# Semaphore accounting for the low halves of the split GRU inputs, shared between the Pool and Vector engines

A Trainium2 kernel in raw Bass, reviewed for correctness before it was run.

## The reference

~~~python
import numpy as np
import jax
import jax.numpy as jnp
def _softmax(x, axis=-1):
    return jax.nn.softmax(x, axis=axis)
def _gelu(x):
    return jax.nn.gelu(x, approximate=True)
def _silu(x):
    return jax.nn.silu(x)
def _sigmoid(x):
    return jax.nn.sigmoid(x)
def _layernorm(x, axis=-1, eps=1e-05):
    m = jnp.mean(x, axis=axis, keepdims=True)
    v = jnp.var(x, axis=axis, keepdims=True)
    return (x - m) / jnp.sqrt(v + eps)
def _scatter_add(tgt, idx, src, axis=0):
    return tgt.at[idx].add(src)
def _segment_sum(src, seg, n):
    return jax.ops.segment_sum(src, seg, n)
kernel_name = 'mk_adaln_ffn_d1_seqx_r8_eb8bde'
def setup_inputs(seed: int=0):
    np.random.seed(seed)
    _w = jnp.asarray
    def _rec_inputs():
        import jax
        import jax.numpy as jnp
        _rk = jax.random.key(seed)
        x = -1.394e-06 + 0.9999 * jax.random.normal(jax.random.fold_in(_rk, 1), (128, 32, 256), jnp.float32)
        _lenS = 32 - jax.random.randint(jax.random.fold_in(_rk, 7), (128,), 0, max(1, 32 // 4) + 1, jnp.int32)
        _lenS2 = 32 - jax.random.randint(jax.random.fold_in(_rk, 8), (128,), 0, max(1, 32 // 4) + 1, jnp.int32)
        cond_2048 = -0.00499425 + 1.0058 * jax.random.normal(jax.random.fold_in(_rk, 11), (128, 256), jnp.float32)
        return (x, cond_2048)
    x, cond_2048 = _rec_inputs()
    def _L0_cond_setup():
        import jax, jax.numpy as jnp
        import numpy as np
        B, T, D = (16, 128, 256)
        key = jax.random.key(seed)
        k0, k1, k2, k3 = jax.random.split(key, 4)
        scale = 1.0 / np.sqrt(D)
        return {'initial_state': jax.random.normal(k0, (B, D), jnp.float32), 'inputs': jax.random.normal(k1, (B, T, D), jnp.float32), 'W_ih': jax.random.normal(k2, (D, 3 * D), jnp.float32) * scale, 'W_hh': jax.random.normal(k3, (D, 3 * D), jnp.float32) * scale, 'b_ih': jnp.zeros((3 * D,), jnp.float32), 'b_hh': jnp.zeros((3 * D,), jnp.float32)}
    _L0_cond_all = _L0_cond_setup()
    _L0_cond_in = {k: v for k, v in _L0_cond_all.items() if k in ('W_ih', 'W_hh', 'b_ih', 'b_hh')}
    del _L0_cond_all
    def _L0_ffn_setup():
        import jax, jax.numpy as jnp
        import numpy as np
        GROUP_SIZE = 64
        def ternary_quant(w_fp32, g=GROUP_SIZE):
            w = w_fp32.astype(jnp.bfloat16)
            w_g = w.reshape(-1, g)
            scale = jnp.clip(jnp.mean(jnp.abs(w_g), axis=-1, keepdims=True), 1e-08, None)
            q = jnp.clip(jnp.round(w_g / scale), -1, 1)
            w_hat = (q * scale).reshape(w.shape)
            return w + jax.lax.stop_gradient(w_hat - w)
        def rms_norm(x):
            eps = jnp.finfo(x.dtype).eps.astype(jnp.float32)
            xf = x.astype(jnp.float32)
            inv = jax.lax.rsqrt(jnp.mean(xf * xf, axis=-1, keepdims=True) + eps)
            return (xf * inv).astype(x.dtype)
        key = jax.random.key(seed)
        k1, k2, k3 = jax.random.split(key, 3)
        B, S, D = (2, 256, 256)
        H = 4 * D
        x = jax.random.normal(k1, (B, S, D), dtype=jnp.float32).astype(jnp.bfloat16)
        w_gate_up = jax.random.normal(k2, (2 * H, D), dtype=jnp.float32) * 0.02
        w_proj = jax.random.normal(k3, (D, H), dtype=jnp.float32) * 0.02
        return {'x': x, 'w_gate_up': w_gate_up, 'w_proj': w_proj}
    _L0_ffn_all = _L0_ffn_setup()
    _L0_ffn_in = {k: v for k, v in _L0_ffn_all.items() if k in ('w_gate_up', 'w_proj')}
    del _L0_ffn_all
    return {'x': x, 'cond_2048': cond_2048, 'L0_cond_W_ih': _L0_cond_in['W_ih'], 'L0_cond_W_hh': _L0_cond_in['W_hh'], 'L0_cond_b_ih': _L0_cond_in['b_ih'], 'L0_cond_b_hh': _L0_cond_in['b_hh'], 'L0_ffn_w_gate_up': _L0_ffn_in['w_gate_up'], 'L0_ffn_w_proj': _L0_ffn_in['w_proj']}
def reference(x, cond_2048, L0_cond_W_ih, L0_cond_W_hh, L0_cond_b_ih, L0_cond_b_hh, L0_ffn_w_gate_up, L0_ffn_w_proj):
    import jax
    import jax.numpy as jnp
    def _L0_cond_ref(initial_state, inputs, W_ih, W_hh, b_ih, b_hh):
        import jax, jax.numpy as jnp
        import numpy as np
        B, T, D = (16, 128, 256)
        def cell(h, x):
            gi = x @ W_ih + b_ih
            gh = h @ W_hh + b_hh
            i_r, i_z, i_n = jnp.split(gi, 3, axis=-1)
            h_r, h_z, h_n = jnp.split(gh, 3, axis=-1)
            r = jax.nn.sigmoid(i_r + h_r)
            z = jax.nn.sigmoid(i_z + h_z)
            n = jnp.tanh(i_n + r * h_n)
            h_new = (1.0 - z) * n + z * h
            return (h_new, h_new)
        xs = jnp.swapaxes(inputs, 0, 1)
        _, hs = jax.lax.scan(cell, initial_state, xs)
        return jnp.swapaxes(hs, 0, 1)
    def _L0_ffn_ref(x, w_gate_up, w_proj):
        import jax, jax.numpy as jnp
        import numpy as np
        GROUP_SIZE = 64
        def ternary_quant(w_fp32, g=GROUP_SIZE):
            w = w_fp32.astype(jnp.bfloat16)
            w_g = w.reshape(-1, g)
            scale = jnp.clip(jnp.mean(jnp.abs(w_g), axis=-1, keepdims=True), 1e-08, None)
            q = jnp.clip(jnp.round(w_g / scale), -1, 1)
            w_hat = (q * scale).reshape(w.shape)
            return w + jax.lax.stop_gradient(w_hat - w)
        def rms_norm(x):
            eps = jnp.finfo(x.dtype).eps.astype(jnp.float32)
            xf = x.astype(jnp.float32)
            inv = jax.lax.rsqrt(jnp.mean(xf * xf, axis=-1, keepdims=True) + eps)
            return (xf * inv).astype(x.dtype)
        wq_gu = ternary_quant(w_gate_up)
        gu = jnp.einsum('bsd,hd->bsh', x, wq_gu)
        gate, up = jnp.split(gu, 2, axis=-1)
        h = jax.nn.silu(gate) * up
        hn = rms_norm(h)
        wq_p = ternary_quant(w_proj)
        return jnp.einsum('bsh,dh->bsd', hn, wq_p)
    x = x + _L0_ffn_ref(_L0_cond_ref(cond_2048, x, L0_cond_W_ih, L0_cond_W_hh, L0_cond_b_ih, L0_cond_b_hh), L0_ffn_w_gate_up, L0_ffn_w_proj)
    return x
_drawn_inputs = setup_inputs
def setup_inputs(seed=0):
    import zlib
    import numpy as np
    out = dict(_drawn_inputs(seed))
    spreads = {'L0_cond_b_ih': (0.0, 0.1), 'L0_cond_b_hh': (0.0, 0.1)}
    factors = {}
    for name, (base, spread) in spreads.items():
        noise = np.random.default_rng([zlib.crc32(name.encode()), seed]).standard_normal(out[name].shape)
        drawn = base * np.exp(spread * noise) if base else spread * noise
        out[name] = jnp.asarray(drawn.astype(out[name].dtype))
    for name, factor in factors.items():
        out[name] = (out[name] * factor).astype(out[name].dtype)
    return out
~~~

## The kernel before

This version failed with a semaphore race:

~~~text
SemaphoreRace: Pool (I-109) increments semaphore 149:x_lo from 2 to 3 and is not ordered after PE (I-1702)'s wait for it >= 2, which can be met by DVE (I-909) (incremented it to 2) and also by this update: on hardware the wait may pass after either.
~~~

~~~python
from contextlib import ExitStack
import concourse.bass as bass
from concourse import mybir
ALU = mybir.AluOpType
ACT = mybir.ActivationFunctionType
F32 = mybir.dt.float32
F32R = mybir.dt.float32r
BF16 = mybir.dt.bfloat16
P = 128
KD = 2
GS = 4
QG = 64
EPS = 2.0 ** -23
RING = 4
PE_BEFORE = [["C6", "G0", "in", "C7", "S"], ["G2", "U2", "in", "D0"],
             ["G4", "U4", "in", "D2"], ["G6", "U6", "in", "G7", "D4", "U7"]]
PE_AFTER = [["U0", "n", "G1", "U1"], ["n", "G3", "U3", "D1"], ["n", "G5", "U5", "D3"], ["n", "D5"]]
PE_LAST = [["G6", "U6", "G7", "U7"], ["D4", "D5"]]
PE_ALONE = ["G0", "C6", "U0", "G1", "C7", "U1", "S", "G2", "U2", "G3", "U3", "G4", "D0", "D1", "U4", "D2", "G5",
            "U5", "D3", "G6", "U6", "D4", "G7", "U7", "D5", "D6", "T6", "T7", "D7"]
def f32(ap):
    return ap.bitcast(F32)
def gru_ffn(nc, x, x_t, cond, cond_t, w_ih, w_hh, b_ih, b_hh, w_gate_up_t, w_proj_t, out):
    B, T, D = x.shape
    H = w_proj_t.shape[0]
    HT = H // P
    NG = T // GS
    G3 = 3 * D
    assert B == P and D == KD * P and HT == 8 and w_gate_up_t.shape[1] == 2 * H and GS == 4
    with ExitStack() as ctx:
        def sb(name, shape, dt=F32):
            return ctx.enter_context(nc.sbuf_tensor(name, shape, dt))
        def psum(name, shape):
            return ctx.enter_context(nc.psum_tensor(name, shape, F32))
        def sem(name):
            return ctx.enter_context(nc.semaphore(name))
        ps_rz = psum("ps_rz", [P, 512])
        ps_n = psum("ps_n", [P, 512])
        ps_gate = psum("ps_gate", [P, 2, 512])
        ps_up = psum("ps_up", [P, 512])
        ps_out = psum("ps_out", [P, GS, D])
        ps_hT = psum("ps_hT", [P, KD, P])
        x_all = sb("x_all", [P, T, D])
        xT_all = sb("xT_all", [P, KD, T, P])
        cT = sb("cT", [P, KD, P])
        xT_hi = sb("xT_hi", [P, 2, KD, P], F32R)
        xT_lo = sb("xT_lo", [P, 2, KD, P], F32R)
        wi_hi = sb("wi_hi", [P, KD, G3], F32R)
        wi_lo = sb("wi_lo", [P, KD, G3], F32R)
        wh_hi = sb("wh_hi", [P, KD, G3], F32R)
        wh_lo = sb("wh_lo", [P, KD, G3], F32R)
        b_row = sb("b_row", [1, 2, G3])
        ones_row = sb("ones_row", [1, P])
        bias = sb("bias", [P, 2, 512])
        ident = sb("ident", [P, P])
        ones = sb("ones", [P, 1])
        table = sb("table", [P, 1])
        rz = sb("rz", [P, 2 * D])
        r_hn = sb("r_hn", [P, D])
        n_pre = sb("n_pre", [P, D])
        n_act = sb("n_act", [P, D])
        omz = sb("omz", [P, D])
        zh = sb("zh", [P, D])
        omz_n = sb("omz_n", [P, D])
        h_nat = sb("h_nat", [P, 2, D])
        new_hi = sb("new_hi", [P, KD, GS - 1, P], F32R)
        new_lo = sb("new_lo", [P, KD, GS - 1, P], F32R)
        grp_hi = sb("grp_hi", [P, KD, GS, P], F32R)
        grp_lo = sb("grp_lo", [P, KD, GS, P], F32R)
        wguT = sb("wguT", [P, KD, 2 * H], F32R)
        wpT = sb("wpT", [P, HT, D], F32R)
        q_abs = sb("q_abs", [P, 4, 512], BF16)
        q_sign = sb("q_sign", [P, 4, 512], BF16)
        q_mean = sb("q_mean", [P, 2, 512], BF16)
        q_scale = sb("q_scale", [P, 2, 512], BF16)
        q_keep = sb("q_keep", [P, 2, 512], BF16)
        q_sk = sb("q_sk", [P, 2, 512], BF16)
        q_ones = sb("q_ones", [P, P], BF16)
        work = sb("work", [P, 8, 512])
        sg, gsg, hid, hid_sq = (work[:, 2 * i:2 * i + 2, :] for i in range(4))
        hid_hi = sb("hid_hi", [P, RING, 512], F32R)
        hid_lo = sb("hid_lo", [P, RING, 512], F32R)
        sq_sum = sb("sq_sum", [P, 512])
        ms = sb("ms", [P, GS])
        inv = sb("inv", [P, GS])
        minus_half = sb("minus_half", [P, GS])
        o_st = sb("o_st", [P, GS, D])
        wi, wh = (work[:, 4 * i:4 * i + 3, :].rearrange("p j c -> p (j c)")
                  .rearrange("p (k n) -> p k n", k=KD) for i in range(2))
        raw = x_all[:].rearrange("p t d -> p (t d)")
        wgu = raw[:, 0:KD * 2 * H].rearrange("p (k n) -> p k n", k=KD)
        wpj = raw[:, KD * 2 * H:KD * 2 * H + HT * D].rearrange("p (j d) -> p j d", j=HT)
        q_diff, q_mag = (o_st[:, 2 * i:2 * i + 2, :].rearrange("p a c -> p (a c)").bitcast(BF16)
                         .rearrange("p (a c) -> p a c", a=2) for i in range(2))
        ld_x0, ld_x1, ld_xr, ld_x, ld_c, ld_cT, ld_b = (
            sem(n) for n in ("ld_x0", "ld_x1", "ld_xr", "ld_x", "ld_c", "ld_cT", "ld_b"))
        ld_wi, ld_wh = ([sem(f"{n}{k}") for k in range(KD)] for n in ("ld_wi", "ld_wh"))
        ld_w = [sem(f"ld_w{i}") for i in range(5)]
        zeroed, consts = sem("zeroed"), sem("consts")
        wi_hi_ok, wi_ok, wh_hi_ok, wh_ok = sem("wi_hi_ok"), sem("wi_ok"), sem("wh_hi_ok"), sem("wh_ok")
        b_sum_ok, biased = sem("b_sum_ok"), sem("biased")
        q_sum = sem("q_sum")
        q_abs_ok, q_sign_ok, q_mean_ok = sem("q_abs_ok"), sem("q_sign_ok"), sem("q_mean_ok")
        q_scale_ok, q_keep_ok, q_sk_ok, q_w_ok = (sem(n) for n in
                                                  ("q_scale_ok", "q_keep_ok", "q_sk_ok", "q_w_ok"))
        q_diff_ok, q_mag_ok = sem("q_diff_ok"), sem("q_mag_ok")
        rz_sum, n_sum, hT = sem("rz_sum"), sem("n_sum"), sem("hT")
        rz_ok, n_ok, h_hi, x_hi = (sem(n) for n in ("rz_ok", "n_ok", "h_hi", "x_hi"))
        rz_seed, n_seed = sem("rz_seed"), sem("n_seed")
        r_hn_ok, n_pre_ok, zh_ok, omz_n_ok, h_ok, h_lo, x_lo = (
            sem(n) for n in ("r_hn_ok", "n_pre_ok", "zh_ok", "omz_n_ok", "h_ok", "h_lo", "x_lo"))
        grp_hi_ok, grp_lo_ok = sem("grp_hi_ok"), sem("grp_lo_ok")
        gate, up = sem("gate"), sem("up")
        sg_ok, hid_hi_ok, hid_sq_ok = sem("sg_ok"), sem("hid_hi_ok"), sem("hid_sq_ok")
        gsg_ok, hid_ok, hid_lo_ok = sem("gsg_ok"), sem("hid_ok"), sem("hid_lo_ok")
        sq_added, sq_last = sem("sq_added"), sem("sq_last")
        down, sq_tok, ms_ok, inv_ok, o_half, o_ok, stored = (
            sem(n) for n in ("down", "sq_tok", "ms_ok", "inv_ok", "o_half", "o_ok", "stored"))
        def up_bank(G, j):
            free = isinstance(G, int) and (G == NG - 1 and j % 2 or G == NG - 2 and j == HT - 1)
            return ps_rz if free else ps_up
        def sq_bank(G):
            return ps_n[:, 0:GS] if isinstance(G, int) and G >= NG - 2 else ps_gate[:, 1, 0:GS]
        def state(hi_lo, s):
            new, grp = (new_hi, grp_hi) if hi_lo == "hi" else (new_lo, grp_lo)
            return new[:, :, s, :] if s < GS - 1 else grp[:, :, s, :]
        units = [("gu", k, r) for r in (0, HT) for k in range(KD)]
        units += [("gu", k, r) for r in (4, HT + 4) for k in range(KD)]
        units += [("pj", 0, j) for j in range(0, HT, 2)]
        NU = len(units)
        row_tiles = (0, HT, 4, HT + 4)
        FIRST_LATE = 10
        def prepared(g, s, first):
            u = first + 2 * (GS * g + s) if isinstance(g, int) else NU
            return (u, u + 1) if 0 <= u < NU else ()
        def started(g, s):
            return prepared(g, s, 2)
        def summed(g, s):
            return prepared(g, s, 0)
        def finished(g, s):
            return prepared(g, s, -2)
        def q_sum_bank(u):
            i = 2 * (u % 2)
            return ps_out[:, i:i + 2, :].rearrange("p a d -> p (a d)")
        def unit_part(u, gate_up, proj):
            kind, k, r = units[u]
            if kind == "gu":
                return gate_up[:, k, r * P:(r + 4) * P]
            return proj[:, r:r + 2, :].rearrange("p j d -> p (j d)")
        block = ctx.enter_context(nc.Block())
        @block.sync
        def _(sp):
            gu = w_gate_up_t.rearrange("(k p) n -> p k n", p=P)
            xt = x_t.rearrange("(k p) t b -> p k t b", p=P)
            def load_gate_up(i):
                cols = slice(row_tiles[i] * P, (row_tiles[i] + 4) * P)
                sp.dma_start(wgu[:, :, cols], gu[:, :, cols]).then_inc(ld_w[i], 16)
            for i, b in enumerate((b_ih, b_hh)):
                sp.dma_start(b_row[:, i, :], b.rearrange("(o n) -> o n", o=1)).then_inc(ld_b, 16)
            sp.dma_start(xT_all[:, :, 0:2, :], xt[:, :, 0:2, :]).then_inc(ld_x0, 16)
            for k in range(KD):
                sp.dma_start(wi[:, k], w_ih[k * P:(k + 1) * P, :]).then_inc(ld_wi[k], 16)
            sp.dma_start(cT[:], cond_t.rearrange("(k p) b -> p k b", p=P)).then_inc(ld_cT, 16)
            for k in range(KD):
                sp.dma_start(wh[:, k], w_hh[k * P:(k + 1) * P, :]).then_inc(ld_wh[k], 16)
            sp.dma_start(h_nat[:, 1, :], cond).then_inc(ld_c, 16)
            load_gate_up(0)
            sp.dma_start(xT_all[:, :, 2:2 * GS, :], xt[:, :, 2:2 * GS, :]).then_inc(ld_x1, 16)
            for i in range(1, 4):
                load_gate_up(i)
            sp.dma_start(wpj, w_proj_t.rearrange("(j p) d -> p j d", p=P)).then_inc(ld_w[4], 16)
            sp.dma_start(xT_all[:, :, 2 * GS:T, :], xt[:, :, 2 * GS:T, :]).then_inc(ld_xr, 16)
            sp.wait_ge(q_sign_ok, NU)
            sp.dma_start(x_all[:], x).then_inc(ld_x, 16)
            def store(G):
                sp.wait_ge(o_ok, G + 1)
                sp.dma_start(out[:, bass.ts(G, GS), :], o_st[:]).then_inc(stored, 16)
            with sp.Fori(0, NG - 1) as G:
                store(G)
            for s, written in ((0, o_half), (2, o_ok)):
                sp.wait_ge(written, 1 if s == 0 else NG)
                sp.dma_start(out[:, T - GS + s:T - GS + s + 2, :], o_st[:, s:s + 2, :]).then_inc(stored, 16)
            sp.wait_ge(stored, 16 * (NG + 1))
        @block.gpsimd
        def _(pool):
            nc.gpsimd.memset(ones_row[:], 1.0).then_inc(consts, 1)
            pool.wait_ge(consts, 1)
            nc.gpsimd.memset(q_ones[:], 0.0).then_inc(zeroed, 1)
            nc.gpsimd.memset(ident[:], 0.0).then_inc(zeroed, 1)
            nc.gpsimd.memset(ones[:], 1.0).then_inc(consts, 1)
            nc.gpsimd.memset(minus_half[:], -0.5).then_inc(consts, 1)
            pool.wait_ge(zeroed, 2)
            nc.gpsimd.affine_select(out=ident[:], in_=ident[:], compare_op=ALU.not_equal, fill=1.0,
                                    base=0, pattern=[[-1, P]], channel_multiplier=1).then_inc(consts, 1)
            for h in range(P // QG):
                pool.wait_ge(consts, 4 + h)
                block_ones = q_ones[h * QG:(h + 1) * QG, h * QG:(h + 1) * QG]
                nc.gpsimd.memset(block_ones, 1.0).then_inc(consts, 1)
            def straight_through(u):
                if u == 0:
                    pool.wait_ge(consts, 6)
                b = u % 2
                pool.wait_ge(q_scale_ok, u + 1)
                if u >= 2:
                    pool.wait_ge(q_w_ok, u - 1)
                nc.gpsimd.tensor_tensor(q_diff[:, b], q_scale[:, b], q_abs[:, u % 4],
                                        ALU.subtract).then_inc(q_diff_ok, 1)
                pool.wait_ge(q_diff_ok, u + 1)
                nc.gpsimd.tensor_tensor(q_mag[:, b], q_abs[:, u % 4], q_diff[:, b],
                                        ALU.add).then_inc(q_mag_ok, 1)
            for s in range(GS + 1):
                if s < GS:
                    pool.wait_ge(x_hi, s + 3)
                    nc.gpsimd.tensor_tensor(xT_lo[:, s % 2], xT_all[:, :, s + 2, :], f32(xT_hi[:, s % 2]),
                                            ALU.subtract).then_inc(x_lo, 1)
                straight_through(2 * s)
                straight_through(2 * s + 1)
            def tile(G, j):
                n = 8 * G + j
                pool.wait_ge(hid_hi_ok, n + 1)
                nc.gpsimd.tensor_tensor(hid_lo[:, j % RING], hid[:, j % 2], f32(hid_hi[:, j % RING]),
                                        ALU.subtract).then_inc(hid_lo_ok, 1)
                if j:
                    pool.wait_ge(hid_sq_ok, n + 1)
                    if j > 1:
                        pool.wait_ge(sq_added, 7 * G + j - 1)
                    nc.gpsimd.tensor_tensor(sq_sum[:], sq_sum[:], hid_sq[:, j % 2],
                                            ALU.add).then_inc(sq_added, 1)
            def finish(G):
                pool.wait_ge(ms_ok, G + 1)
                nc.gpsimd.tensor_tensor(inv[:], ms[:], minus_half[:], ALU.pow).then_inc(inv_ok, 1)
            def iteration(g, carry):
                alone = isinstance(g, int) and g == NG
                if carry:
                    tile(g - 2, 7)
                    if not alone:
                        finish(g - 2)
                for j in range(HT - 1):
                    tile(g - 1, j)
                    if alone and j == 0:
                        finish(g - 2)
                    if isinstance(g, int) and g == 1 and j == 1:
                        for u in range(FIRST_LATE, NU):
                            straight_through(u)
            iteration(1, False)
            with pool.Fori(2, NG) as g:
                iteration(g, True)
            iteration(NG, True)
            finish(NG - 1)
        @block.scalar
        def _(act):
            def rz_gates(t):
                act.wait_ge(rz_sum, t + 1)
                nc.scalar.activation(rz[:], ps_rz[:], ACT.Sigmoid).then_inc(rz_ok, 1)
            def seed_rz(t):
                act.wait_ge(rz_ok, t)
                nc.scalar.copy(ps_rz[:], bias[:, 0, :]).then_inc(rz_seed, 1)
            def seed_n(t):
                act.wait_ge(n_pre_ok, t)
                nc.scalar.copy(ps_n[:], bias[:, 1, :]).then_inc(n_seed, 1)
            def n_gate(t):
                act.wait_ge(n_pre_ok, t + 1)
                nc.scalar.activation(n_act[:], n_pre[:], ACT.Tanh).then_inc(n_ok, 1)
            def state_hi(t, s):
                act.wait_ge(hT, t + 1)
                nc.scalar.copy(state("hi", s), ps_hT[:]).then_inc(h_hi, 1)
            def input_hi(t, b):
                nc.scalar.copy(xT_hi[:, b], xT_all[:, :, t, :]).then_inc(x_hi, 1)
            def silu_part(G, j):
                act.wait_ge(gate, 8 * G + j + 1)
                nc.scalar.activation(sg[:, j % 2], ps_gate[:, j % 2], ACT.Sigmoid).then_inc(sg_ok, 1)
            def hidden_parts(G, j):
                act.wait_ge(hid_ok, 8 * G + j + 1)
                nc.scalar.copy(hid_hi[:, j % RING], hid[:, j % 2]).then_inc(hid_hi_ok, 1)
                if j == 0:
                    if not (isinstance(G, int) and G == 0):
                        act.wait_ge(sq_tok, G)
                    nc.scalar.activation(sq_sum[:], hid[:, 0], ACT.Square).then_inc(hid_sq_ok, 1)
                    return
                if j >= 3:
                    act.wait_ge(sq_added, 7 * G + j - 2)
                elif not (isinstance(G, int) and G == 0):
                    act.wait_ge(sq_added, 7 * G)
                nc.scalar.activation(hid_sq[:, j % 2], hid[:, j % 2], ACT.Square).then_inc(hid_sq_ok, 1)
            def q_abs_of(u):
                kind, _, r = units[u]
                act.wait_ge(ld_w[row_tiles.index(r) if kind == "gu" else 4], 16)
                if u >= 4:
                    act.wait_ge(q_mag_ok, u - 3)
                    act.wait_ge(q_keep_ok, u - 3)
                nc.scalar.activation(q_abs[:, u % 4], unit_part(u, wgu, wpj), ACT.Abs).then_inc(q_abs_ok, 1)
            def q_signs(u):
                if u >= 4:
                    act.wait_ge(q_sk_ok, u - 3)
                nc.scalar.activation(q_sign[:, u % 4], unit_part(u, wgu, wpj), ACT.Sign).then_inc(q_sign_ok, 1)
            def q_means(u):
                b = u % 2
                act.wait_ge(q_sum, u + 1)
                if u >= 2:
                    act.wait_ge(q_scale_ok, u - 1)
                nc.scalar.activation(q_mean[:, b], q_sum_bank(u), ACT.Copy,
                                     scale=1.0 / QG).then_inc(q_mean_ok, 1)
            act.wait_ge(consts, 2)
            nc.scalar.activation(table[:], ones[:], ACT.Sigmoid)
            act.wait_ge(ld_x0, 16)
            input_hi(0, 0)
            for k in range(KD):
                act.wait_ge(ld_wi[k], 16)
                nc.scalar.copy(wi_hi[:, k], wi[:, k]).then_inc(wi_hi_ok, 1)
            act.wait_ge(biased, 1)
            nc.scalar.copy(bias[:, 1, :], ps_n[:]).then_inc(n_seed, 1)
            act.wait_ge(biased, 2)
            nc.scalar.copy(bias[:, 0, :], ps_rz[:]).then_inc(rz_seed, 1)
            act.wait_ge(ld_cT, 16)
            nc.scalar.copy(state("hi", GS - 1), cT[:]).then_inc(h_hi, 1)
            for k in range(KD):
                act.wait_ge(ld_wh[k], 16)
                nc.scalar.copy(wh_hi[:, k], wh[:, k]).then_inc(wh_hi_ok, 1)
            input_hi(1, 1)
            q_abs_of(0)
            q_abs_of(1)
            q_signs(0)
            q_signs(1)
            def iteration(g, ffn, carry):
                for s in range(GS):
                    t = GS * g + s
                    last = isinstance(g, int) and g == NG - 1
                    if carry and s == 0:
                        hidden_parts(g - 2, 7)
                    rz_gates(t)
                    if isinstance(g, int) and g == 0 and s == 0:
                        act.wait_ge(ld_x1, 16)
                    if isinstance(g, int) and g == 1 and s == 2:
                        act.wait_ge(ld_xr, 16)
                    if not (last and s == 3):
                        seed_rz(t + 1)
                    if not (last and s >= 2):
                        input_hi(t + 2, s % 2)
                    if ffn:
                        for u in summed(g, s):
                            q_means(u)
                    n_gate(t)
                    if not (last and s == 3):
                        seed_n(t + 1)
                    if ffn and s == 3:
                        silu_part(g - 1, 6)
                    if ffn and s:
                        hidden_parts(g - 1, 2 * s - 1)
                    if not ffn:
                        for u in summed(g, s):
                            q_means(u)
                    if ffn:
                        silu_part(g - 1, 7 if s == 3 else 2 * s)
                    state_hi(t, s)
                    if s == 3:
                        nc.scalar.copy(grp_hi[:, :, 0:3, :], f32(new_hi[:])).then_inc(grp_hi_ok, 1)
                    for u in started(g, s):
                        q_abs_of(u)
                    if ffn:
                        hidden_parts(g - 1, 2 * s)
                        if s < 3:
                            silu_part(g - 1, 2 * s + 1)
                    for u in started(g, s):
                        q_signs(u)
            iteration(0, False, False)
            iteration(1, True, False)
            with act.Fori(2, NG - 1) as g:
                iteration(g, True, True)
            iteration(NG - 1, True, True)
            hidden_parts(NG - 2, 7)
            for j in range(HT):
                silu_part(NG - 1, j)
                if j:
                    hidden_parts(NG - 1, j - 1)
            act.wait_ge(hid_ok, HT * NG)
            nc.scalar.copy(hid_hi[:, (HT - 1) % RING], hid[:, (HT - 1) % 2]).then_inc(hid_hi_ok, 1)
        @block.vector
        def _(dve):
            def candidate(t, s):
                dve.wait_ge(rz_ok, t + 1)
                dve.wait_ge(n_sum, t + 1)
                nc.vector.tensor_tensor(r_hn[:], rz[:, 0:D], ps_n[:, D:2 * D], ALU.mult).then_inc(r_hn_ok, 1)
                dve.wait_ge(r_hn_ok, t + 1)
                nc.vector.tensor_tensor(n_pre[:], r_hn[:], ps_n[:, 0:D], ALU.add).then_inc(n_pre_ok, 1)
                nc.vector.tensor_scalar(omz[:], rz[:, D:2 * D], -1.0, 1.0, ALU.mult, ALU.add)
                nc.vector.tensor_tensor(zh[:], rz[:, D:2 * D], h_nat[:, (s + 1) % 2, :],
                                        ALU.mult).then_inc(zh_ok, 1)
            def new_state(t, s):
                dve.wait_ge(n_ok, t + 1)
                dve.wait_ge(zh_ok, t + 1)
                nc.vector.tensor_tensor(omz_n[:], omz[:], n_act[:], ALU.mult).then_inc(omz_n_ok, 1)
                dve.wait_ge(omz_n_ok, t + 1)
                nc.vector.tensor_tensor(h_nat[:, s % 2, :], omz_n[:], zh[:], ALU.add).then_inc(h_ok, 1)
            def state_lo(t, s):
                dve.wait_ge(h_hi, t + 2)
                nc.vector.tensor_tensor(state("lo", s), ps_hT[:], f32(state("hi", s)),
                                        ALU.subtract).then_inc(h_lo, 1)
            def input_lo(t, b):
                dve.wait_ge(x_hi, t + 1)
                nc.vector.tensor_tensor(xT_lo[:, b], xT_all[:, :, t, :], f32(xT_hi[:, b]),
                                        ALU.subtract).then_inc(x_lo, 1)
            def gated(G, j):
                dve.wait_ge(sg_ok, 8 * G + j + 1)
                nc.vector.tensor_tensor(gsg[:, j % 2], sg[:, j % 2], ps_gate[:, j % 2],
                                        ALU.mult).then_inc(gsg_ok, 1)
            def hidden(G, j):
                n = 8 * G + j
                dve.wait_ge(gsg_ok, n + 1)
                dve.wait_ge(up, n + 1)
                if not (isinstance(G, int) and n < 2):
                    dve.wait_ge(hid_sq_ok, n - 1)
                    dve.wait_ge(hid_lo_ok, n - 1)
                nc.vector.tensor_tensor(hid[:, j % 2], gsg[:, j % 2], up_bank(G, j)[:],
                                        ALU.mult).then_inc(hid_ok, 1)
            def mean_square(G):
                dve.wait_ge(sq_tok, G + 1)
                nc.vector.tensor_scalar(ms[:], sq_bank(G), 1.0 / H, EPS, ALU.mult,
                                        ALU.add).then_inc(ms_ok, 1)
            def rows_out(G):
                dve.wait_ge(down, G + 1)
                dve.wait_ge(inv_ok, G + 1)
                if not (isinstance(G, int) and G == 0):
                    dve.wait_ge(stored, 16 * G)
                for s in range(GS):
                    last = nc.vector.scalar_tensor_tensor(
                        out=o_st[:, s, :], in0=ps_out[:, s, :], scalar=inv[:, s:s + 1],
                        in1=x_all[:, GS * G + s, :], op0=ALU.mult, op1=ALU.add)
                    if isinstance(G, int) and G == NG - 1 and s == 1:
                        last.then_inc(o_half, 1)
                last.then_inc(o_ok, 1)
            def scale_and_mask(u):
                dve.wait_ge(q_mean_ok, u + 1)
                if u >= 2:
                    dve.wait_ge(q_diff_ok, u - 1)
                nc.vector.tensor_scalar(q_scale[:, u % 2], q_mean[:, u % 2], 1e-8, None,
                                        ALU.max).then_inc(q_scale_ok, 1)
                dve.wait_ge(q_scale_ok, u + 1)
                nc.vector.scalar_tensor_tensor(out=q_keep[:, u % 2], in0=q_scale[:, u % 2],
                                               scalar=257.0 / 512.0, in1=q_abs[:, u % 4], op0=ALU.mult,
                                               op1=ALU.is_lt).then_inc(q_keep_ok, 1)
            def ternary(u):
                dve.wait_ge(q_keep_ok, u + 1)
                dve.wait_ge(q_sign_ok, u + 1)
                nc.vector.tensor_tensor(q_sk[:, u % 2], q_keep[:, u % 2], q_sign[:, u % 4],
                                        ALU.mult).then_inc(q_sk_ok, 1)
            def signed(u):
                b = u % 2
                dve.wait_ge(q_mag_ok, u + 1)
                dve.wait_ge(q_sk_ok, u + 1)
                nc.vector.tensor_tensor(unit_part(u, wguT, wpT), q_mag[:, b], q_sk[:, b], ALU.mult).then_inc(q_w_ok, 1)
            dve.wait_ge(ld_b, 32)
            nc.vector.tensor_tensor(b_row[:, 0, 0:2 * D], b_row[:, 0, 0:2 * D], b_row[:, 1, 0:2 * D],
                                    ALU.add).then_inc(b_sum_ok, 1)
            input_lo(0, 0)
            for k in range(KD):
                dve.wait_ge(wi_hi_ok, k + 1)
                nc.vector.tensor_tensor(wi_lo[:, k], wi[:, k], f32(wi_hi[:, k]), ALU.subtract).then_inc(wi_ok, 1)
            dve.wait_ge(h_hi, 1)
            nc.vector.tensor_tensor(state("lo", GS - 1), cT[:], f32(state("hi", GS - 1)),
                                    ALU.subtract).then_inc(h_lo, 1)
            for k in range(KD):
                dve.wait_ge(wh_hi_ok, k + 1)
                nc.vector.tensor_tensor(wh_lo[:, k], wh[:, k], f32(wh_hi[:, k]), ALU.subtract).then_inc(wh_ok, 1)
            input_lo(1, 1)
            dve.wait_ge(ld_c, 16)
            def iteration(g, ffn, carry):
                for s in range(GS):
                    t = GS * g + s
                    last = isinstance(g, int) and g == NG - 1
                    if ffn and s:
                        gated(g - 1, 2 * s - 1)
                        hidden(g - 1, 2 * s - 1)
                    early = ffn and s == 1
                    if early:
                        for u in finished(g, s):
                            signed(u)
                    candidate(t, s)
                    new_state(t, s)
                    if isinstance(g, int) and g == 1 and s == 0:
                        dve.wait_ge(x_lo, t + 2)
                    if not (last and s >= 2) and not (isinstance(g, int) and g == 0):
                        input_lo(t + 2, s % 2)
                    if not early:
                        for u in finished(g, s)[:1]:
                            signed(u)
                    for u in summed(g, s)[:1]:
                        scale_and_mask(u)
                    if ffn:
                        gated(g - 1, 2 * s)
                        if s:
                            hidden(g - 1, 2 * s)
                        if s == 3 and not last:
                            gated(g - 1, 7)
                            hidden(g - 1, 7)
                    if carry and s == 0:
                        mean_square(g - 2)
                    state_lo(t, s)
                    if s == 3:
                        nc.vector.tensor_copy(grp_lo[:, :, 0:3, :], f32(new_lo[:])).then_inc(grp_lo_ok, 1)
                    if last and s == 3:
                        gated(g - 1, 7)
                        hidden(g - 1, 7)
                    if ffn and s == 0:
                        hidden(g - 1, 0)
                    if not early:
                        for u in finished(g, s)[1:]:
                            signed(u)
                    for u in summed(g, s)[1:]:
                        scale_and_mask(u)
                    for u in summed(g, s):
                        ternary(u)
                    if carry and s == 0:
                        rows_out(g - 2)
            iteration(0, False, False)
            dve.wait_ge(ld_xr, 16)
            iteration(1, True, False)
            dve.wait_ge(ld_x, 16)
            with dve.Fori(2, NG - 1) as g:
                iteration(g, True, True)
            iteration(NG - 1, True, True)
            for j in range(HT):
                gated(NG - 1, j)
                hidden(NG - 1, j)
                if j == 1:
                    mean_square(NG - 2)
                if j == 2:
                    rows_out(NG - 2)
            dve.wait_ge(hid_ok, HT * NG)
            dve.wait_ge(sq_added, (HT - 1) * NG - 2)
            nc.vector.tensor_tensor(hid_sq[:, (HT - 1) % 2], hid[:, (HT - 1) % 2], hid[:, (HT - 1) % 2],
                                    ALU.mult).then_inc(sq_last, 1)
            dve.wait_ge(hid_hi_ok, HT * NG)
            dve.wait_ge(hid_lo_ok, HT * NG - 1)
            nc.vector.tensor_tensor(hid_lo[:, (HT - 1) % RING], hid[:, (HT - 1) % 2],
                                    f32(hid_hi[:, (HT - 1) % RING]), ALU.subtract).then_inc(hid_lo_ok, 1)
            mean_square(NG - 1)
            rows_out(NG - 1)
        @block.tensor
        def _(pe):
            def three_passes(dst, hi, lo, w_hi, w_lo, cols, stop):
                for k in range(KD):
                    pe.matmul(dst, hi[:, k, :], w_hi[:, k, cols], start=False, stop=False, skip_group_check=True)
                    pe.matmul(dst, hi[:, k, :], w_lo[:, k, cols], start=False, stop=False, skip_group_check=True)
                for k in range(KD):
                    mm = pe.matmul(dst, lo[:, k, :], w_hi[:, k, cols], start=False, stop=stop and k == KD - 1,
                                   skip_group_check=True)
                return mm
            def input_rz(t, b):
                pe.wait_ge(rz_seed, t + 1)
                pe.wait_ge(x_lo, t + 1)
                three_passes(ps_rz[:], xT_hi[:, b], xT_lo[:, b], wi_hi, wi_lo, slice(0, 512), False)
            def input_n(t, b):
                pe.wait_ge(n_seed, t + 1)
                three_passes(ps_n[:, 0:D], xT_hi[:, b], xT_lo[:, b], wi_hi, wi_lo, slice(512, G3), False)
            def state_product(t, s):
                hi, lo = state("hi", (s - 1) % GS), state("lo", (s - 1) % GS)
                pe.wait_ge(h_hi, t + 1)
                cols = slice(0, 512)
                for k in range(KD):
                    pe.matmul(ps_rz[:], hi[:, k, :], wh_hi[:, k, cols], start=False, stop=False, skip_group_check=True)
                    pe.matmul(ps_rz[:], hi[:, k, :], wh_lo[:, k, cols], start=False, stop=False, skip_group_check=True)
                pe.wait_ge(h_lo, t + 1)
                for k in range(KD):
                    mm = pe.matmul(ps_rz[:], lo[:, k, :], wh_hi[:, k, cols], start=False, stop=(k == KD - 1),
                                   skip_group_check=True)
                mm.then_inc(rz_sum, 1)
                three_passes(ps_n[:, D:2 * D], hi, lo, wh_hi, wh_lo, slice(512, G3), True).then_inc(n_sum, 1)
            def transpose_state(t, s):
                pe.wait_ge(h_ok, t + 1)
                for k in range(KD):
                    mm = pe.transpose(ps_hT[:, k, :], h_nat[:, s % 2, k * P:(k + 1) * P], ident[:])
                mm.then_inc(hT, 1)
            def hidden_product(bank, G, j, row_tile, signal):
                for k in range(KD):
                    w = wguT[:, k, row_tile * P:(row_tile + 1) * P]
                    for i, part in enumerate((grp_hi, grp_lo)):
                        mm = pe.matmul(bank, w, part[:, k].rearrange("p s b -> p (s b)"),
                                       start=(k == 0 and i == 0), stop=(k == KD - 1 and i == 1))
                mm.then_inc(signal, 1)
            def gate_product(G, j):
                n = 8 * G + j
                if isinstance(G, int) and G == 0 and j in (0, 4):
                    pe.wait_ge(q_w_ok, j + 4)
                if j == 1 and not (isinstance(G, int) and G in (0, NG - 1)):
                    pe.wait_ge(ms_ok, G)
                if j == 0:
                    pe.wait_ge(grp_hi_ok, G + 1)
                    pe.wait_ge(grp_lo_ok, G + 1)
                if not (isinstance(G, int) and n < 2):
                    pe.wait_ge(gsg_ok, n - 1)
                hidden_product(ps_gate[:, j % 2], G, j, j, gate)
            def up_product(G, j):
                n = 8 * G + j
                alone = isinstance(G, int) and G == NG - 1
                if isinstance(G, int) and G == NG - 2 and j == HT - 1:
                    pe.wait_ge(rz_ok, T)
                elif alone:
                    pe.wait_ge(hid_ok, n - 1)
                elif not (isinstance(G, int) and n < 1):
                    pe.wait_ge(hid_ok, n)
                hidden_product(up_bank(G, j)[:], G, j, HT + j, up)
            def down_product(G, j):
                if isinstance(G, int) and G == 0:
                    pe.wait_ge(q_w_ok, HT + j // 2 + 1)
                    pe.wait_ge(q_mean_ok, NU)
                elif j == 0:
                    pe.wait_ge(o_ok, G)
                for part, ok in ((hid_hi, hid_hi_ok), (hid_lo, hid_lo_ok)):
                    pe.wait_ge(ok, 8 * G + j + 1)
                    for s in range(GS):
                        mm = pe.matmul(ps_out[:, s, :], part[:, j % RING, s * P:(s + 1) * P], wpT[:, j, :],
                                       start=(j == 0 and s % 2 == 0 and part is hid_hi),
                                       stop=(j == HT - 1 and part is hid_lo), skip_group_check=True)
                if j == HT - 1:
                    mm.then_inc(down, 1)
            def token_squares(G):
                pe.wait_ge(sq_added, 7 * (G + 1))
                if not (isinstance(G, int) and G == NG - 2):
                    pe.wait_ge(gsg_ok, 8 * (G + 1))
                for s in range(GS):
                    mm = pe.matmul(sq_bank(G)[:, s:s + 1], sq_sum[:, s * P:(s + 1) * P], ones[:],
                                   start=True, stop=True)
                mm.then_inc(sq_tok, 1)
            def last_squares(j):
                if j == HT - 2:
                    pe.wait_ge(sq_added, 7 * NG - 1)
                    pe.wait_ge(ms_ok, NG - 1)
                    squares = sq_sum[:]
                else:
                    pe.wait_ge(sq_last, 1)
                    squares = hid_sq[:, (HT - 1) % 2]
                for s in range(GS):
                    mm = pe.matmul(sq_bank(NG - 1)[:, s:s + 1], squares[:, s * P:(s + 1) * P], ones[:],
                                   start=(s == 0 and j == HT - 2), stop=(j == HT - 1), skip_group_check=True)
                if j == HT - 1:
                    mm.then_inc(sq_tok, 1)
            def q_group_sums(u):
                pe.wait_ge(q_abs_ok, u + 1)
                if u >= 2:
                    pe.wait_ge(q_mean_ok, u - 1)
                pe.matmul(q_sum_bank(u), q_ones[:], q_abs[:, u % 4],
                          start=True, stop=True).then_inc(q_sum, 1)
            def ffn_item(g, item):
                kind, j = item[0], int(item[1:] or 0)
                if kind == "G":
                    gate_product(g - 1, j)
                elif kind == "U":
                    up_product(g - 1, j)
                elif kind == "D":
                    down_product(g - 1, j)
                elif kind == "C":
                    down_product(g - 2, j)
                elif kind == "S":
                    token_squares(g - 2)
                else:
                    last_squares(j)
            def iteration(g, ffn, carry):
                for s in range(GS):
                    t = GS * g + s
                    last = isinstance(g, int) and g == NG - 1
                    state_product(t, s)
                    for u in summed(g, s):
                        q_group_sums(u)
                    before, after = PE_LAST if last and s == 3 else (PE_BEFORE[s], PE_AFTER[s])
                    for item in before:
                        if item == "in":
                            input_rz(t + 1, (s + 1) % 2)
                        elif ffn and (carry or item[0] not in "CS"):
                            ffn_item(g, item)
                    transpose_state(t, s)
                    for item in after:
                        if item == "n":
                            input_n(t + 1, (s + 1) % 2)
                        elif ffn:
                            ffn_item(g, item)
            pe.wait_ge(consts, 6)
            pe.wait_ge(ld_b, 32)
            for i in range(2):
                mm = pe.matmul(ps_n[:, i * D:(i + 1) * D], ones_row[:], b_row[:, i, 2 * D:G3],
                               start=(i == 0), stop=(i == 1), skip_group_check=True)
            mm.then_inc(biased, 1)
            pe.wait_ge(b_sum_ok, 1)
            pe.matmul(ps_rz[:], ones_row[:], b_row[:, 0, 0:2 * D], start=True, stop=True).then_inc(biased, 1)
            pe.wait_ge(wi_ok, KD)
            input_rz(0, 0)
            input_n(0, 0)
            pe.wait_ge(wh_ok, KD)
            iteration(0, False, False)
            iteration(1, True, False)
            with pe.Fori(2, NG - 1) as g:
                iteration(g, True, True)
            iteration(NG - 1, True, True)
            pe.wait_ge(rz_ok, T)
            pe.wait_ge(n_pre_ok, T)
            for item in PE_ALONE:
                ffn_item(NG, item)
_INS = [('x', (0, 1, 2)), ('x', (2, 1, 0)), ('cond_2048', (0, 1)), ('cond_2048', (1, 0)),
        ('L0_cond_W_ih', (0, 1)), ('L0_cond_W_hh', (0, 1)), ('L0_cond_b_ih', (0,)), ('L0_cond_b_hh', (0,)),
        ('L0_ffn_w_gate_up', (1, 0)), ('L0_ffn_w_proj', (1, 0))]
_OUTS = [((128, 32, 256), 'float32')]
def kernel(**inputs):
    import numpy as _np
    import concourse.bacc as _bacc
    from concourse import mybir as _mybir
    from concourse.bass_utils import run_bass_kernel_spmd as _run
    nc = _bacc.Bacc("TRN2", target_bir_lowering=False, num_devices=1)
    arrays, args = {}, []
    for i, (name, axes) in enumerate(_INS):
        a = _np.ascontiguousarray(_np.transpose(inputs[name], axes))
        arrays[f"in_{i}_{name}_dram"] = a
        args.append(nc.dram_tensor(f"in_{i}_{name}_dram", a.shape, _mybir.dt.from_np(a.dtype), kind="ExternalInput").ap())
    for i, (shape, dtype) in enumerate(_OUTS):
        dt = _mybir.dt.from_np(_np.dtype(dtype))
        args.append(nc.dram_tensor(f"out_{i}_dram", shape, dt, kind="ExternalOutput").ap())
    gru_ffn(nc, *args)
    r = _run(nc, [arrays], core_ids=[0])
    got = tuple(r.results[0][f"out_{i}_dram"] for i in range(len(_OUTS)))
    return got[0]
~~~

## The change

The low half of each input step is computed by the Vector engine for steps 0, 1 and 6 onward, and by Pool for steps 2 to 5. The change gives Pool's four results their own semaphore, `x_lo_early`, so that each of the two counters has a single producing engine. The tensor engine's `input_rz` picks the counter and threshold from the step number. The Vector wait that ordered the two producers on the shared counter is removed.

~~~diff
--- before.py
+++ after.py
@@ -105,8 +105,9 @@
                                                   ("q_scale_ok", "q_keep_ok", "q_sk_ok", "q_w_ok"))
         q_diff_ok, q_mag_ok = sem("q_diff_ok"), sem("q_mag_ok")
         rz_sum, n_sum, hT = sem("rz_sum"), sem("n_sum"), sem("hT")
         rz_ok, n_ok, h_hi, x_hi = (sem(n) for n in ("rz_ok", "n_ok", "h_hi", "x_hi"))
+        x_lo_early = sem("x_lo_early")
         rz_seed, n_seed = sem("rz_seed"), sem("n_seed")
         r_hn_ok, n_pre_ok, zh_ok, omz_n_ok, h_ok, h_lo, x_lo = (
             sem(n) for n in ("r_hn_ok", "n_pre_ok", "zh_ok", "omz_n_ok", "h_ok", "h_lo", "x_lo"))
         grp_hi_ok, grp_lo_ok = sem("grp_hi_ok"), sem("grp_lo_ok")
@@ -211,9 +212,9 @@
             for s in range(GS + 1):
                 if s < GS:
                     pool.wait_ge(x_hi, s + 3)
                     nc.gpsimd.tensor_tensor(xT_lo[:, s % 2], xT_all[:, :, s + 2, :], f32(xT_hi[:, s % 2]),
-                                            ALU.subtract).then_inc(x_lo, 1)
+                                            ALU.subtract).then_inc(x_lo_early, 1)
                 straight_through(2 * s)
                 straight_through(2 * s + 1)
             def tile(G, j):
                 n = 8 * G + j
@@ -475,10 +476,8 @@
                         for u in finished(g, s):
                             signed(u)
                     candidate(t, s)
                     new_state(t, s)
-                    if isinstance(g, int) and g == 1 and s == 0:
-                        dve.wait_ge(x_lo, t + 2)
                     if not (last and s >= 2) and not (isinstance(g, int) and g == 0):
                         input_lo(t + 2, s % 2)
                     if not early:
                         for u in finished(g, s)[:1]:
@@ -546,9 +545,12 @@
                                    skip_group_check=True)
                 return mm
             def input_rz(t, b):
                 pe.wait_ge(rz_seed, t + 1)
-                pe.wait_ge(x_lo, t + 1)
+                if isinstance(t, int) and 2 <= t < 2 + GS:
+                    pe.wait_ge(x_lo_early, t - 1)
+                else:
+                    pe.wait_ge(x_lo, t + 1 if isinstance(t, int) and t < 2 else t + 1 - GS)
                 three_passes(ps_rz[:], xT_hi[:, b], xT_lo[:, b], wi_hi, wi_lo, slice(0, 512), False)
             def input_n(t, b):
                 pe.wait_ge(n_seed, t + 1)
                 three_passes(ps_n[:, 0:D], xT_hi[:, b], xT_lo[:, b], wi_hi, wi_lo, slice(512, G3), False)
~~~

## The check

The check is the build for the chip, then a run in the instruction-level simulator with its race detector on. The run must end, and the outputs must be finite and agree with the reference within bounds. The ways it can end:

A. it passes
B. a data race: two accesses to the same memory (SBUF, PSUM or DRAM) that nothing orders, a PSUM bank conflict among them
C. a semaphore race: a wait that different increments can meet, or an increment or clear that is not ordered with a wait and can change what the wait sees
D. deadlock or hang: instructions wait on each other for ever, whether the build finds the cycle, the simulator stops, or the run times out
E. NaN or inf turns up in an output or on the way
F. wrong values: finite, but they differ from the reference by more than the check allows
G. a read of memory that was never written or still holds another tile's data, or an access out of bounds
H. the build refuses the kernel: no space, an operand or instruction that the hardware rules do not allow, or a check of the builder such as low-precision accumulation
I. the chip stops the program with an error

## The review, before the run

**Counts on `x_lo`.** Only Vector increments it now. `input_lo(0, 0)` and `input_lo(1, 1)` bring it to 1 and 2. Iteration 0 adds nothing because of `not (isinstance(g, int) and g == 0)`. From iteration 1, step t produces input t+2, so inputs 6, 7, 8 give 3, 4, 5. PE waits `t + 1 - GS`, which is 3, 4, 5 for the same inputs. The last input, 31, gives 28, and the wait is 28. Inside `Fori` t is symbolic and takes the `else` branch, which is right because t is at least 9 there. The conditional expression covers the whole threshold.

**Counts on `x_lo_early`.** Pool increments four times, for inputs 2 to 5. PE waits `t - 1`, that is 1 to 4. Input 5 is consumed in iteration 1, where t is still an int.

**Reuse of `xT_lo` without the removed wait.**
- Vector's `input_lo(6, 0)` overwrites the slot Pool filled for input 4. It follows `candidate(4)` and `new_state(4)`, which need `n_sum >= 5`.
- PE reaches that count only after `input_rz(4)`, which waited `x_lo_early >= 3`, and after `input_n(4)`. Pool's write and PE's reads both come first.
- Input 7 over input 5 closes the same way through `x_lo_early >= 4`.
- Pool's first writes wait `x_hi >= s + 3`. Act raises that after `rz_sum >= s + 1`, so PE has finished with the slot and with Vector's write of inputs 0 and 1.

**Reuse of `xT_hi`.** Act's `input_hi(t + 2, ...)` waits `rz_sum >= t + 1`. PE's product for step t waited for the low half, so the engine that subtracted has already read the slot.

**Did the removed wait protect anything else?** It also implied that Pool had finished units 0 to 5. The quantiser has its own waits:
- `signed(u)` waits `q_mag_ok`.
- `scale_and_mask(u)` waits `q_diff_ok >= u - 1`.
- `q_abs_of(u)` waits `q_mag_ok` and `q_keep_ok` at u-3.
- `straight_through(u)` waits `q_w_ok >= u - 1`.

**Deadlock.** PE at step 4 needs input 5. Pool produces it after units 4 and 5, which need `q_scale_ok >= 6` and `q_w_ok >= 4`, both reached in Vector's step 2. `D0` at step 5 needs `q_w_ok >= 9` and `q_mean_ok >= 12`. The first comes from the early `signed(8)`, the second from `q_means(11)` ahead of `n_gate(5)`. Units 10 and 11 on Pool follow `tile(0, 1)`, whose inputs Act produces in step 5. No cycle was found.

**Aliased buffers.** `q_diff` and `q_mag` lie in `o_st`, and `signed(11)` precedes the first `rows_out`. The weights lie in `x_all`, and the x load waits `q_sign_ok >= 12`, after Act's last read.

**FFN ring and tail.** Every `U` product that allows a `hid_hi`/`hid_lo` slot to be rewritten follows the `D` product that read it, in `PE_ALONE` too. `stored` ends at 7·16 + 32 = 144, which equals 16·9. `sq_added` ends at 55, as `last_squares` expects.

**PSUM seeding.** The bias matmuls cover all columns of `ps_rz` and `ps_n`. Act then rewrites only data, which leaves the accumulate bits set, as the Trainium skill's page "PSUM — Partial Sum Buffer" states.

**Numerics and build.** The arithmetic is unchanged. The factor 257/512 is the bf16 rounding midpoint above 0.5, and the strict compare matches round-to-even. One more semaphore is about 70 in all.

**Least trusted place.** `hid_lo_ok` is the one compute counter still incremented by two engines: Pool up to 63, Vector for 64. PE's `D6` waits for 63, and Vector's increment is not ordered after that wait. However, `dve.wait_ge(hid_lo_ok, HT * NG - 1)` orders it after Pool's 63rd. Whichever value PE sees, Pool's result is there. In the failed version Pool's increment of `x_lo` had no order with Vector's step to 2, which was a real ambiguity. A detector that ignores order between increments would still object here.

A 0.80, B 0.04, C 0.09, D 0.03, E 0.005, F 0.02, G 0.005, H 0.005, I 0.005

Forecast: A

## The result

The version passed the check.

## Why

**The earlier ambiguity.** Before the change, Vector raised `x_lo` for inputs 0 and 1, and Pool raised the same counter for inputs 2 to 5. PE's wait for 2 belongs to `input_rz(1, 1)`, which needs Vector's `input_lo(1, 1)`.

Pool's first subtract waited for `x_hi >= 3`; Pool's waits before it are on counters that Pool itself raises. Act raises `x_hi` to 3 after `rz_sum >= 1`, which needs `wh_ok >= 2`. On Vector, `input_lo(1, 1)` stands behind the instruction that raises `wh_ok` to 2. So nothing made Pool wait for it. Pool's increment could have supplied the second count while `xT_lo[:, 1]` was unwritten. The printed message names this case.

**One producer per counter.** Pool now ends in `.then_inc(x_lo_early, 1)`, so `x_lo` has only Vector as producer, in queue order. A count of 2 can only mean inputs 0 and 1.

**Thresholds.** PE waits 1 to 4 on `x_lo_early` for inputs 2 to 5. Input 6 is Vector's third increment and PE waits `t + 1 - GS`, which is 3. Input 31 is the 28th and the wait is 28. In the loop `t` is symbolic and at least 9, so the `else` branch is right.

Two slips would have broken this; neither was run:
- With `t + 1` kept in the `else` branch, PE would wait for 7 at input 6. The count stops at 4, because Vector's fifth increment stands behind `candidate(6)`, which needs a product that PE issues after that wait. The kernel would hang.
- With the range written `2 <= t < GS`, inputs 4 and 5 would wait 1 and 2 on `x_lo`, which already stands at 2. PE could then read the slots while Pool writes them.

**The removed Vector wait.** It asked for `x_lo >= 6` at step 4, in front of the `input_lo` that would make the third increment. On the split counter it would have stopped Vector for ever at 2, so it could not stay as written (not run with it kept).

The data do not need it. Vector's write of input 6 over input 4 follows `dve.wait_ge(n_sum, t + 1)` in `candidate(4)`. PE reaches that count only after `input_rz(4)` waited `x_lo_early >= 3` and `input_n(4)` read the slot. Input 7 over input 5 is ordered in the same way through the count of 4.

**Pool's first writes.** Input 2 goes over input 0 and input 3 over input 1. Their `x_hi` waits imply `rz_sum` of 1 and 2, so PE has finished its reads, and it waited for Vector's writes before them.

**The other counter with two producers.** `hid_lo_ok` gets 63 increments from Pool and one from Vector. Vector first executes `dve.wait_ge(hid_lo_ok, HT * NG - 1)`, so its increment can only be the 64th. PE's wait for 63 cannot pass without all of Pool's results. The pass shows that the detector accepts this order.

**What is not settled.** The edits were run only together. The earlier run shows one race and says nothing about what followed it. The detector's full rule is not printed, so whether another cure, such as a Pool wait on `x_lo >= 2`, would pass is not shown.

## On a chip

No chip run is shown. Agreement with the reference after 32 recurrent steps on silicon is not shown by the simulator pass.

## The review in hindsight

The forecast was right. Two steps decided it. The first was asking what the removed wait had protected and replacing it with a chain: `candidate(4)` needs `n_sum >= 5`, and PE gets there only after `x_lo_early >= 3` and its own reads of the slot. The second was counting both counters to their ends, 4 and 28, against PE's thresholds.

The review also found the one remaining counter with two producers, `hid_lo_ok`, and closed it with the line that orders Vector's increment after Pool's 63rd. The pass agrees with that reading.

Two things were left short. The review said that Pool's increment "had no order with Vector's step to 2" without giving the chain through `wh_ok`, `rz_sum` and `x_hi` that shows it. It also did not note that the removed wait would have hung Vector on the split counter, so that the line could not stay as written and its removal was not merely harmless.

## What to carry to other kernels

When two engines raise one counter, check for each threshold that the increments below it must come first; an order that holds in one simulated run is not enough, as the first result shows. Splitting the counter removed the ambiguity here, but every wait on the old counter must be recounted, above all a wait on the engine that is now the only producer. For each wait that is removed, name the other chain that keeps the buffer's old reader and writer ahead of the new write.
